# A change to a kernel

A Trainium2 kernel in raw Bass. Each change is traced through the code before it is run; then its result is given, and at the end why.

## The inputs

From the reference program:

~~~python
kernel_name = 'mk_seq_postln_d2_jaxref_r8_9a7290'
~~~

The reference program's inputs, by name, type and shape:

~~~text
L0_attn_hidden_states: float32 [8, 512, 128]
L0_attn_Wq: float32 [128, 1024]
L0_attn_Wk: float32 [128, 1024]
L0_attn_Wv: float32 [128, 1024]
L0_attn_Wo: float32 [1024, 128]
L0_attn_rel_bias_table: float32 [32, 16]
L0_ffn_gate_W: float32 [128, 8]
L0_ffn_gate_b: float32 [8]
L0_ffn_W1: float32 [8, 128, 256]
L0_ffn_b1: float32 [8, 256]
L0_ffn_W2: float32 [8, 256, 128]
L0_ffn_b2: float32 [8, 128]
L0_ffn_ln_gamma: float32 [128]
L0_ffn_ln_beta: float32 [128]
L1_attn_qkv_w: float32 [128, 384]
L1_attn_qkv_b: float32 [384]
L1_attn_qn_scale: float32 [8]
L1_attn_qn_bias: float32 [8]
L1_attn_kn_scale: float32 [8]
L1_attn_kn_bias: float32 [8]
L1_attn_ttt_gate: float32 [128, 512]
L1_attn_ttt_val: float32 [128, 512]
L1_attn_ttt_proj: float32 [512, 128]
L1_attn_proj_w: float32 [128, 128]
L1_attn_proj_b: float32 [128]
L1_ffn_norm_weight: float32 [128]
L1_ffn_router_weight: float32 [16, 128]
L1_ffn_router_bias: float32 [16]
L1_ffn_fc1_weight: float32 [16, 512, 128]
L1_ffn_fc1_bias: float32 [16, 512]
L1_ffn_fc2_weight: float32 [16, 128, 512]
L1_ffn_fc2_bias: float32 [16, 128]
~~~

## The kernel

This version passes the check below. Parts that the changes do not touch are left out, as marked.

~~~python
from contextlib import ExitStack
import math
import numpy as np
import concourse.bass as bass
from concourse import mybir
from concourse.alu_op_type import AluOpType as ALU
F32 = mybir.dt.float32
F32R = mybir.dt.float32r
BF16 = mybir.dt.bfloat16
I32 = mybir.dt.int32
U32 = mybir.dt.uint32
ACT = mybir.ActivationFunctionType
AX = mybir.AxisListType
P = 128
D = 128
BATCH, SEQ = 8, 512
N_TOK = BATCH * SEQ
TILES = N_TOK // P
# ... lines 19 to 32 left out
class Core:
# ... lines 34 to 37 left out
    def sem(self, name):
        self.n += 1
        self.semaphores.append(self.nc.alloc_semaphore(f"{name}_{self.n}"))
        return self.semaphores[-1]
# ... lines 42 to 45 left out
    def sb(self, stack, name, shape, dt=F32):
        self.n += 1
        return stack.enter_context(self.nc.sbuf_tensor(f"{name}_{self.n}", shape, dt))
# ... lines 49 to 51 left out
def prepare(core, ins, keep):
# ... lines 53 to 57 left out
    keep["x_in"] = x_in = core.sem("x_in")
    with ExitStack() as st:
# ... lines 60 to 64 left out
        names = ("b_in", "zeroed", "line_done", "line_copied", "line_out", "w_hi_ready")
        b_in, zeroed, line_done, line_copied, line_out, w_hi_ready = (core.sem(n) for n in names)
        w_in = [core.sem(f"w_in{i}") for i in range(3)]
# ... lines 68 to 79 left out
        def _(pool):
            pool.memset(ident[:, :], 0.0).then_inc(zeroed, 1)
            pool.wait_ge(zeroed, 1)
# ... lines 83 to 104 left out
def transpose_tokens(core, src, dst, ident):
    nc = core.nc
    with ExitStack() as st:
        bank = [core.ps(st, f"tt{i}", [P, 4, P]) for i in range(4)]
        turn_done, by_act, by_dve = core.sem("tt_done"), core.sem("tt_by_act"), core.sem("tt_by_dve")
# ... lines 110 to 128 left out
def transpose_parts(core, src, parts, ident):
    nc = core.nc
    hi, lo = parts
    with ExitStack() as st:
        bank = [core.ps(st, f"tp{i}", [P, 4, P]) for i in range(4)]
        turn_done, hi_ready, lo_ready = core.sem("tp_done"), core.sem("tp_hi"), core.sem("tp_lo")
# ... lines 135 to 155 left out
def attention(core, ins, keep):
# ... lines 157 to 161 left out
    PAIRS = HEADS // 2
    STEPS = PAIRS * BATCH
    GROUP = 4
    GW = GROUP * D_KV
    with ExitStack() as st:
# ... lines 167 to 184 left out
        (score_done, scored, exp_done, inv_ready, turn_done, turned_hi, turned_lo, ctx_done, ctx_ready,
         val_done, val_hi, val_lo, qk_done, qk_hi, qk_lo, staged, x_turned, x_hi, x_lo, sum_done, scaled_ready, added) = (core.sem(n) for n in names)
        block = st.enter_context(nc.Block())
        def steps_of(step):
            for s in range(STEPS + 2):
                step(s, s // PAIRS, s % PAIRS, s >= STEPS - PAIRS)
        bias_in, wo_in = [core.sem(f"bias_in{i}") for i in range(HEADS // 2)], core.sem("wo_in")
# ... lines 192 to 199 left out
        is_step = lambda s: 0 <= s < STEPS
        after = lambda s, n: s >= n
# ... lines 202 to 334 left out
        def _(act):
# ... lines 336 to 360 left out
            def exps(s, p, i, a):
                act.wait_ge(scored, 8 * s + 2 * i + a + 1)
                act.activation(prob[p][a][:, i, :], prob[p][a][:, i, :], ACT.Exp, bias=negmax[p][:, i, a:a + 1], scale=-1.0,
                               accum_out=total[p][:, i, a:a + 1]).then_inc(exp_done, 1)
# ... lines 365 to 402 left out
        def _(dve):
# ... lines 404 to 431 left out
            def scale_head(back, r, a):
# ... lines 433 to 436 left out
                dve.tensor_tensor(scaled[a][:, :, :], out_ps[:, :].rearrange("p (t d) -> p t d", t=QT),
                                  inv[r % 4][:, :, a:a + 1].to_broadcast([P, QT, D]), ALU.mult).then_inc(scaled_ready, 1)
# ... lines 439 to 480 left out
def layernorm(core, src, dst):
# ... lines 482 to 484 left out
    with ExitStack() as st:
# ... lines 486 to 488 left out
        summed, meaned, centred, last_centred, squared, var_ready, var_eps, std_ready, inv_ready, scaled = (core.sem("ln_" + n) for n in (
            "summed", "meaned", "centred", "last_centred", "squared", "var_ready", "var_eps", "std_ready", "inv_ready", "scaled"))
        block = st.enter_context(nc.Block())
        tiles = [slice(g * G, (g + 1) * G) for g in range(GROUPS)]
        wide = lambda v, g: v[:, tiles[g]].unsqueeze(2).to_broadcast([P, G, D])
        @block.vector
        def _(dve):
            for g in range(GROUPS):
                dve.tensor_reduce(tot[:, tiles[g]], src[:, tiles[g], :], AX.X, ALU.add).then_inc(summed, 1)
                dve.wait_ge(summed, g + 1)
# ... lines 499 to 546 left out
def gates_0(core, ins, keep):
    nc = core.nc
    xT, hot, top = keep["xT"], keep["hot"], keep["top"]
    with ExitStack() as st:
# ... lines 551 to 555 left out
        logits_done, did, exp_done, rank_ready = (core.sem(n) for n in ("logits_done", "did", "exp_done", "rank_ready"))
        block = st.enter_context(nc.Block())
        over = lambda v: v.unsqueeze(2).to_broadcast([P, TILES, E_0])
        along = lambda v: v[:, :].unsqueeze(1).to_broadcast([P, TILES, E_0])
# ... lines 560 to 576 left out
            def then(instruction):
                done[0] += 1
                instruction.then_inc(did, 1)
                dve.wait_ge(did, done[0])
# ... lines 581 to 601 left out
def places_0(core, keep):
# ... lines 603 to 605 left out
    with ExitStack() as st:
        ones, before = core.sb(st, "ones", [P, P]), core.sb(st, "before", [P, P])
# ... lines 608 to 619 left out
        ones_ready, const_ready, counted, did, tiled, weighed, turned_back = (core.sem(n) for n in (
            "ones_ready", "const_ready", "counted", "did", "tiled", "weighed", "turned_back"))
# ... lines 622 to 624 left out
        def _(pool):
# ... lines 626 to 637 left out
            for i in range(R):
                pool.wait_ge(tiled, i + 1)
                pool.tensor_tensor(what[i][:, :, 1, :], in_tile[i][:, :, :], top[:, i, :].unsqueeze(2).to_broadcast([P, TILES, S]),
                                   ALU.mult).then_inc(weighed, 1)
        @block.tensor
        def _(pe):
# ... lines 644 to 646 left out
            pe.matmul(total_ps[:, :, :, :].rearrange("p i t e -> p (i t e)"), ones[:, :],
                      hot[:, :, :, :].rearrange("p i t e -> p (i t e)"), start=True, stop=True).then_inc(counted, 1)
# ... lines 649 to 657 left out
        def _(dve):
            n = 0
            def then(instruction):
                nonlocal n
                n += 1
                instruction.then_inc(did, 1)
                dve.wait_ge(did, n)
            by_expert = lambda v: v[:, :, :, :].rearrange("p i t e -> p i e t")
            apart = lambda v: v[:, :, :].rearrange("p (i e) t -> p i e t", i=R)
            then(dve.memset(carry_t[:, :, 1:], 1.0))
            dve.wait_ge(counted, 1)
            then(dve.tensor_copy(apart(total), by_expert(total_ps)))
            dve.wait_ge(const_ready, CONSTS)
            then(dve.tensor_tensor_scan(flat(run[:, :, :]), flat(carry_t[:, :, :]), flat(total[:, :, :]), 0.0, ALU.mult, ALU.add))
            then(dve.tensor_scalar(groups_i[:, :, :], apart(run)[:, :, :, TILES - 1], float(PAIR * P - 1), None, ALU.add))
# ... lines 673 to 677 left out
            then(dve.scalar_tensor_tensor(slot[:, :, :], flat(base[:, :, :]).unsqueeze(2).to_broadcast([P, R * E_0, TILES]), float(PAIR * P),
                                          slot[:, :, :], ALU.mult, ALU.add))
            then(dve.tensor_tensor(apart(slot), apart(slot), by_expert(before_ps), ALU.add))
            then(dve.tensor_tensor(apart(slot), apart(slot), by_expert(hot), ALU.mult))
# ... lines 682 to 688 left out
            for i in range(R):
                then(dve.tensor_tensor(in_tile[i][:, :, :], high[:, i, :].unsqueeze(2).to_broadcast([P, TILES, S]),
                                       tile_no[:, :].unsqueeze(1).to_broadcast([P, TILES, S]), ALU.is_equal))
                dve.tensor_tensor(in_lane[i][:, :, :], low[:, i, :].unsqueeze(2).to_broadcast([P, TILES, P]),
                                  lane[:, :].unsqueeze(1).to_broadcast([P, TILES, P]), ALU.is_equal).then_inc(tiled, 1)
                if i:
                    dve.wait_ge(turned_back, 2 * i)
                dve.tensor_tensor(what[i][:, :, 0, :], in_tile[i][:, :, :], value[i].unsqueeze(2).to_broadcast([P, TILES, S]),
                                  ALU.mult).then_inc(turned_back, 1)
            for i in range(R):
                then(dve.tensor_tensor(owned[:, i, :, :], upto[:, i, :].unsqueeze(1).to_broadcast([P, K, E_0]),
                                       tile_no[:, 0:K].unsqueeze(2).to_broadcast([P, K, E_0]), ALU.is_le))
            then(dve.tensor_reduce(owner[:, :, :], owned[:, :, :, :], AX.X, ALU.add))
            then(dve.tensor_scalar(expert[:, :, :], owner[:, :, :], float(E_0 - 1), None, ALU.min))
# ... lines 703 to 707 left out
def experts_0(core, keep, i):
# ... lines 709 to 715 left out
    with ExitStack() as st:
# ... lines 717 to 724 left out
        (one_ready, ids_ready, x_turned, x_ready, rest_ready, h_done, hs_ready, h_turned, hT_ready, y_done, y_ready, row_ready) = (core.sem(n) for n in names)
        gathered, sent = [core.sem(f"gathered{j}") for j in range(RING)], [core.sem(f"sent{j}") for j in range(RING)]
# ... lines 727 to 822 left out
        def _(dve):
            if i == 0:
                dve.wait_ge(keep["w_in"], 96)
            def step(n, p):
                m, q = n - 1, (p - 1) % 2
                if live(m):
# ... lines 829 to 832 left out
                    dve.tensor_tensor(hs[q][:, :, :], h_ps[q][:, :].rearrange("p (g h) -> p g h", g=G),
                                      b1[:, bass.ds(e, 1), :].to_broadcast([P, G, H_0]), ALU.add).then_inc(hs_ready, 1)
                m, q, r = n - 3, (p - 1) % 2, (p - 3) % RING
                if live(m):
# ... lines 837 to 840 left out
                    dve.tensor_tensor(y[q][:, :, :], y_ps[q][:, 0:G * D].rearrange("p (g d) -> p g d", g=G),
                                      b2[:, bass.ds(e, 1), :].to_broadcast([P, G, D]), ALU.add).then_inc(y_ready, 1)
# ... lines 843 to 863 left out
def finish_0(core, keep, gamma, beta):
# ... lines 865 to 867 left out
    with ExitStack() as st:
# ... lines 869 to 872 left out
        did, finished = core.sem("fdid"), core.sem("finished")
        fetched = [core.sem(f"fetched{g}") for g in range(GROUPS)]
        centred, squared, var_ready, rooted, inv_ready = ([core.sem(f"{n}{i}") for i in range(2)] for n in (
# ... lines 876 to 878 left out
        by_token = lambda v, g: v[:, tiles[g]].unsqueeze(2).to_broadcast([P, G, D])
        along = lambda v, n: v[:, :].unsqueeze(1).to_broadcast([P, n, D])
# ... lines 881 to 888 left out
            def then(instruction):
                nonlocal n
                n += 1
                instruction.then_inc(did, 1)
                dve.wait_ge(did, n)
# ... lines 894 to 946 left out
def ffn_0(core, ins, keep):
# ... lines 948 to 952 left out
    with ExitStack() as st:
# ... lines 954 to 960 left out
        keep["w_in"], keep["x_out"] = w_in, x_out = core.sem("w_in"), core.sem("x_out")
        keep["gw"], keep["gb"], keep["g_in"] = gw, gb, g_in = core.sb(st, "gw", [P, E_0]), core.sb(st, "gb", [P, E_0]), core.sem("g_in")
# ... lines 963 to 989 left out
def qkv(core, ins, keep):
# ... lines 991 to 993 left out
    with ExitStack() as st:
# ... lines 995 to 1001 left out
        laid, mm_done, biased, squared, summed, rooted, did_a, did_b = (core.sem(n) for n in (
            "laid", "mm_done", "biased", "squared", "summed", "rooted", "did_a", "did_b"))
        eps_done, inv_ready, v_biased = (core.sem(n) for n in ("eps_done", "inv_ready", "v_biased"))
        v_done, v_copied = core.sem("v_done"), core.sem("v_copied")
        block = st.enter_context(nc.Block())
        group = lambda g: slice(g * G, (g + 1) * G)
        def finish(eng, g, did):
            heads = qk[:, group(g), :].rearrange("p t (h d) -> p (t h) d", d=HD)
            wide = lambda v: v[:, group(g), :].rearrange("p t h -> p (t h)").unsqueeze(2).to_broadcast([P, G * 2 * TTT_HEADS, HD])
            eng.wait_ge(inv_ready, g + 1)
            eng.tensor_tensor(heads, heads, wide(inv), ALU.mult).then_inc(did, 1)
            for k, (other, op) in enumerate(((scale, ALU.mult), (shift, ALU.add))):
                eng.wait_ge(did, 3 * (g // 2) + k + 1)
                eng.tensor_tensor(qk[:, group(g), :], qk[:, group(g), :], other[:, :].unsqueeze(1).to_broadcast([P, G, 2 * D]), op).then_inc(did, 1)
# ... lines 1016 to 1028 left out
        def _(dve):
            dve.wait_ge(p_in, 96)
            for g in range(GROUPS + 2):
# ... lines 1032 to 1042 left out
                if 0 <= k < GROUPS:
                    dve.wait_ge(squared, k + 1)
                    dve.tensor_reduce(norm[:, group(k), :], sq[k % 2][:, :, :].rearrange("p t (h d) -> p t h d", d=HD),
                                      AX.X, ALU.add).then_inc(summed, 1)
# ... lines 1047 to 1051 left out
        def _(act):
            for g in range(GROUPS + 1):
                if g < GROUPS:
                    act.wait_ge(biased, G * (g + 1))
                    if g >= 2:
                        act.wait_ge(summed, g - 1)
# ... lines 1058 to 1061 left out
                if g >= 1:
                    act.wait_ge(summed, g)
                    act.activation(norm[:, group(g - 1), :], norm[:, group(g - 1), :], ACT.Sqrt).then_inc(rooted, 1)
        @block.gpsimd
        def _(pool):
            pool.wait_ge(p_in, 96)
            for i, wide in enumerate((scale, shift, scale, shift)):
                half = wide[:, (i // 2) * D:(i // 2 + 1) * D].rearrange("p (h d) -> p h d", d=HD)
                pool.tensor_copy(half, small[:, i, :].unsqueeze(1).to_broadcast([P, TTT_HEADS, HD])).then_inc(laid, 1)
            pool.wait_ge(laid, 4)
            for g in range(GROUPS):
                pool.wait_ge(v_copied, g + 1)
                pool.tensor_tensor(v[:, group(g), :], v[:, group(g), :],
                                   b[:, 2 * D:].unsqueeze(1).to_broadcast([P, G, D]), ALU.add).then_inc(v_biased, 1)
# ... lines 1076 to 1079 left out
def ttt_grads(core, keep, grad_ps):
# ... lines 1081 to 1085 left out
    with ExitStack() as st:
        sb = lambda name, shape: [core.sb(st, f"{name}{i}", shape) for i in range(2)]
# ... lines 1088 to 1098 left out
        (kT_staged, k_staged, u_done, v_done, sg_ready, v_copied, s_ready, h_ready, c_ready, slope_ready, w_ready,
         h_turned, hT_ready, pred_done, dp_ready, dp_turned, dpT_ready, dh_done, du_ready, dv_ready,
         dwp_done, dwg_done, dwv_done, dpT_hi, w_hi, w_lo) = (core.sem(n) for n in names)
# ... lines 1102 to 1245 left out
def newton_schulz(core, keep, grad_ps):
# ... lines 1247 to 1251 left out
    assert NS_ITERS == 5
    with ExitStack() as st:
# ... lines 1254 to 1269 left out
        (copied, squared, totals, rooted, eps_done, inv_ready, turned, const_ready, updated,
         a_done, a_ready, t_ready, aa_done, b_ready, ba_done, ba_ready,
         a2_done, a2_ready, t2_ready, aa2_done, b2_ready, g_done, g_ready,
         x_done, xT_done, x_ready, xT_ready) = (core.sem(n) for n in names)
# ... lines 1274 to 1276 left out
        PAIRS = 2
        nth = lambda r, m: M * r + m + 1
        @block.scalar
        def _(act):
            for m in range(M):
                act.activation(first[m], x_ps[m], ACT.Copy, scale=grad_scale).then_inc(copied, 1)
            for m in range(M):
# ... lines 1284 to 1286 left out
                act.activation(sq[:, :], first[m], ACT.Square, accum_out=part[:, m:m + 1]).then_inc(squared, 1)
# ... lines 1288 to 1398 left out
def ttt_output(core, ins, keep):
    nc = core.nc
    x, qT, wpT = (keep[k] for k in ("x", "q_parts", "projT"))
    with ExitStack() as st:
# ... lines 1403 to 1405 left out
        w_hi, w_lo = core.sem("ow_hi"), core.sem("ow_lo")
# ... lines 1407 to 1412 left out
        p_in, fused, fuse_copied, biased, u_done, sg_ready, s_ready, h_ready, o_done, added = (core.sem(n) for n in (
# ... lines 1414 to 1420 left out
        def _(pool):
            pool.wait_ge(p_in, 32)
            pool.tensor_tensor(x[:, :, :], x[:, :, :], pb[:, :].unsqueeze(1).to_broadcast([P, TILES, D]), ALU.add).then_inc(biased, 1)
# ... lines 1424 to 1495 left out
def ttt_layer(core, ins, keep):
    nc = core.nc
    with ExitStack() as st:
# ... lines 1499 to 1502 left out
        w_in, ones_ready, proj_turned, proj_copied = (core.sem(n) for n in ("w_in", "ones_ready", "proj_turned", "proj_copied"))
        keep["qkv_w"], keep["qkv_b"] = core.sb(st, "qkv_w", [P, 3 * D]), core.sb(st, "qkv_b", [P, 3 * D])
        keep["small"] = core.sb(st, "small", [P, 4, HD])
        keep["p_in"] = p_in = core.sem("p_in")
# ... lines 1507 to 1546 left out
E_1, F_1 = 16, 512
FC = F_1 // P
# ... lines 1549 to 1553 left out
ACC_W = D + 4
def route_1(core, ins, keep):
    nc = core.nc
    x, xT, rows, by_expert, ident = (keep[k] for k in ("x", "xT", "rows", "by_expert", "ident"))
    with ExitStack() as st:
# ... lines 1559 to 1562 left out
        r_in, squared, summed, did, rooted, by_pool = (core.sem(n) for n in ("r_in", "squared", "summed", "did", "rooted", "by_pool"))
        with ExitStack() as ph:
# ... lines 1565 to 1571 left out
            def _(act):
                for g in range(4):
                    if g >= 2:
                        act.wait_ge(summed, g - 1)
# ... lines 1576 to 1578 left out
            def scale(eng, groups, did, n):
                for g in groups:
                    eng.tensor_tensor(xn[:, group(g), :], x[:, group(g), :], inv[:, group(g)].unsqueeze(2).to_broadcast([P, G, D]), ALU.mult).then_inc(did, 1)
                    n += 1
                    eng.wait_ge(did, n)
                    eng.tensor_tensor(xn[:, group(g), :], xn[:, group(g), :], nw[:, :].unsqueeze(1).to_broadcast([P, G, D]), ALU.mult).then_inc(did, 1)
# ... lines 1585 to 1587 left out
            @block.vector
            def _(dve):
                for g in range(4):
                    dve.wait_ge(squared, g + 1)
                    dve.tensor_reduce(ms[:, group(g)], sq[g % 2][:, :, :], AX.X, ALU.add).then_inc(summed, 1)
                dve.wait_ge(summed, 4)
                dve.tensor_scalar(ms[:, :], ms[:, :], 1.0 / D, LN_EPS, ALU.mult, ALU.add).then_inc(did, 1)
                dve.wait_ge(rooted, 1)
                dve.reciprocal(inv[:, :], ms[:, :]).then_inc(did, 1)
                dve.wait_ge(did, 2)
                dve.wait_ge(r_in, 16)
                scale(dve, range(0, 3), did, 2)
            @block.gpsimd
            def _(pool):
                pool.wait_ge(did, 2)
                pool.wait_ge(r_in, 16)
                scale(pool, range(3, 4), by_pool, 0)
        transpose_tokens(core, xn, xT, ident)
        rw, rwT = core.sb(st, "rw", [E_1, D]), core.sb(st, "rwT", [P, E_1])
        rb_col = core.sb(st, "rb_col", [E_1, 1])
        wide = core.sb(st, "wide", [E_1, CHUNKS, SEQ])
        m, r = core.sb(st, "m", [P, TILES]), core.sb(st, "r", [P, TILES])
        w = core.sb(st, "w", [P, TILES, E_1])
        turn_ps = core.ps(st, "turn_ps", [P, E_1])
        logit_ps = core.ps(st, "logit_ps", [P, TILES, E_1])
        wide_ps = [core.ps(st, f"wide_ps{i}", [E_1, SEQ]) for i in range(2)]
        w_in, turned, copied, logits_done, wide_done, wide_ready, spread, did2, exp_done = (core.sem(n) for n in (
            "w_in", "turned", "copied", "logits_done", "wide_done", "wide_ready", "spread", "did2", "exp_done"))
        block = st.enter_context(nc.Block())
        @block.sync
        def _(sp):
            sp.dma_start(rw[:, :], ins["L1_ffn_router_weight"]).then_inc(w_in, 16)
            sp.dma_start(rb_col[:, :], ins["L1_ffn_router_bias"].rearrange("(e a) -> e a", a=1)).then_inc(w_in, 16)
            for c in range(CHUNKS):
                sp.wait_ge(wide_ready, c + 1)
                sp.dma_start(by_expert[c * E_1:(c + 1) * E_1, :], wide[:, c, :]).then_inc(spread, 16)
            sp.wait_ge(spread, 16 * CHUNKS)
        @block.tensor
        def _(pe):
            pe.wait_ge(w_in, 32)
            pe.transpose(turn_ps[:, :], rw[:, :], ident[0:E_1, 0:E_1]).then_inc(turned, 1)
            pe.wait_ge(copied, 1)
            for c in range(CHUNKS + 1):
                if c < CHUNKS:
                    if c >= 2:
                        pe.wait_ge(wide_ready, c - 1)
                    pe.matmul(wide_ps[c % 2][:, :], rwT[:, :], xT[:, c * SEQ:(c + 1) * SEQ], start=True, stop=True).then_inc(wide_done, 1)
                if c >= 1:
                    pe.wait_ge(wide_ready, c)
                    for k in range(4):
                        mm = pe.transpose(logit_ps[:, 4 * (c - 1) + k, :], wide[:, c - 1, k * P:(k + 1) * P], ident[0:E_1, 0:E_1])
            mm.then_inc(logits_done, 1)
        @block.scalar
        def _(act):
            act.wait_ge(turned, 1)
            act.copy(rwT[:, :], turn_ps[:, :]).then_inc(copied, 1)
            for c in range(CHUNKS):
                act.wait_ge(wide_done, c + 1)
                act.activation(wide[:, c, :], wide_ps[c % 2][:, :], ACT.Identity, bias=rb_col[:, 0:1]).then_inc(wide_ready, 1)
            act.wait_ge(did2, 2)
            act.activation(w[:, :, :], w[:, :, :], ACT.Exp).then_inc(exp_done, 1)
        @block.vector
        def _(dve):
            done = [0]
            def then(instruction):
                done[0] += 1
                instruction.then_inc(did2, 1)
                dve.wait_ge(did2, done[0])
            over = lambda v: v[:, :].unsqueeze(2).to_broadcast([P, TILES, E_1])
            dve.wait_ge(logits_done, 1)
            then(dve.tensor_reduce(m[:, :], logit_ps[:, :, :], AX.X, ALU.max))
            then(dve.tensor_tensor(w[:, :, :], logit_ps[:, :, :], over(m), ALU.subtract))
            dve.wait_ge(exp_done, 1)
            then(dve.tensor_reduce(m[:, :], w[:, :, :], AX.X, ALU.add))
            then(dve.reciprocal(r[:, :], m[:, :]))
            then(dve.tensor_tensor(rows[:, :, D:ROW_W], w[:, :, :], over(r), ALU.mult))
def choose_1(core, ins, keep):
    nc = core.nc
    by_expert, slots, ident = keep["by_expert"], keep["slots"], keep["ident"]
    BITS = 31
# ... lines 1668 to 1683 stand in the diff
            block = ph.enter_context(nc.Block())
            @block.sync
            def _(sp):
                sp.dma_start(b1_rows[:, :], ins["L1_ffn_fc1_bias"].rearrange("e (c p) -> (e c) p", p=P)).then_inc(b1_in, 16)
                sp.dma_start(keep["rows_dram"].rearrange("(t p) w -> p t w", p=P), rows[:, :, :]).then_inc(rows_out, 16)
                for e in range(W_RING):
                    sp.dma_start(keep["ew1"][e][:, :, :], ins["L1_ffn_fc1_weight"][e, :, :].rearrange("(c p) d -> p c d", p=P)).then_inc(w_in[e], 16)
                    sp.dma_start(keep["ew2"][e][:, :], ins["L1_ffn_fc2_weight"][e, :, :]).then_inc(w_in[e], 16)
                sp.dma_start(b2_all[:, :], ins["L1_ffn_fc2_bias"].rearrange("e d -> (e d)").partition_broadcast(P)).then_inc(b2_in, 16)
            @block.scalar
            def _(act):
                act.wait_ge(b_turned, 1)
                act.copy(b1_all[:, :], b_ps[:, :]).then_inc(b_ready, 1)
# ... lines 1697 to 1705 stand in the diff
                def then(instruction):
                    nonlocal n
                    n += 1
                    instruction.then_inc(did, 1)
                    dve.wait_ge(did, n)
# ... lines 1711 to 1745 stand in the diff
        sel_total = core.sb(st, "sel_total", [P, 1])
        slot_i, hi_i, lo_i = i32("slot_i", [P, SEQ]), i32("hi_i", [P, SEQ]), i32("lo_i", [P, SEQ])
        hi, lo = core.sb(st, "hi", [P, SEQ]), core.sb(st, "lo", [P, SEQ])
        digits = core.sb(st, "digits", [P, 2, TILES, E_1])
        digit_ps = [core.ps(st, f"digit_ps{i}", [P, 4, P]) for i in range(2)]
        before_ready, sel_did, offs_done, turned, digits_ready = (core.sem(n) for n in ("before_ready", "sel_did", "offs_done", "turned", "digits_ready"))
        ones_ready = core.sem("ones_ready")
        with ExitStack() as ph:
            block = ph.enter_context(nc.Block())
            @block.gpsimd
            def _(pool):
                pool.affine_select(out=before[:, :], in_=same[:, :], compare_op=ALU.is_gt, fill=0.0, base=0,
                                   pattern=[[1, P]], channel_multiplier=-1).then_inc(before_ready, 1)
                pool.memset(ones[:, :], 1.0).then_inc(ones_ready, 1)
            @block.vector
            def _(dve):
                n = 0
                def then(instruction):
                    nonlocal n
                    n += 1
                    instruction.then_inc(sel_did, 1)
                    dve.wait_ge(sel_did, n)
                t = fixed[:, :].bitcast(F32)
                then(dve.tensor_scalar(above[:, :], by_expert[:, :], t, 0.0, ALU.is_gt, ALU.add, accum_out=totals[:, 0:1]))
                then(dve.tensor_scalar(level[:, :], by_expert[:, :], t, 0.0, ALU.is_equal, ALU.add, accum_out=totals[:, 1:2]))
                dve.wait_ge(ones_ready, 1)
                then(dve.tensor_tensor_scan(run[:, :], ones[:, :], level[:, :], 0.0, ALU.mult, ALU.add))
                dve.wait_ge(offs_done, 1)
                then(dve.tensor_scalar(room[:, 0:1], sum_ps[:, 1:2], -1.0, float(CAP), ALU.mult, ALU.add))
                then(dve.tensor_tensor(room[:, 1:2], room[:, 0:1], sum_ps[:, 2:3], ALU.subtract))
                then(dve.scalar_tensor_tensor(level[:, :], run[:, :], room[:, 1:2], level[:, :], ALU.is_le, ALU.mult))
                then(dve.tensor_tensor(above[:, :], above[:, :], level[:, :], ALU.add))
                then(dve.tensor_tensor_scan(run[:, :], ones[:, :], above[:, :], 0.0, ALU.mult, ALU.add))
                then(dve.tensor_copy(sel_total[:, :], run[:, SEQ - 1:SEQ]))
                dve.wait_ge(offs_done, 2)
                then(dve.tensor_copy(offset[:, :], sum_ps[:, 3:4]))
                then(dve.scalar_tensor_tensor(run[:, :], run[:, :], offset[:, :], above[:, :], ALU.add, ALU.mult))
                then(dve.tensor_scalar(slot_i[:, :], run[:, :], -1.0, None, ALU.add))
                then(dve.tensor_single_scalar(hi_i[:, :], slot_i[:, :], 4, ALU.arith_shift_right))
                then(dve.tensor_single_scalar(lo_i[:, :], slot_i[:, :], 15, ALU.bitwise_and))
                then(dve.tensor_copy(hi[:, :], hi_i[:, :]))
                then(dve.tensor_copy(lo[:, :], lo_i[:, :]))
                for i in range(2):
                    dve.wait_ge(turned, i + 1)
                    dve.tensor_copy(digits[:, i, :, :].rearrange("p (s c) e -> p c s e", c=4),
                                    digit_ps[i][:, :, :].rearrange("p c (s e) -> p c s e", e=E_1)).then_inc(digits_ready, 1)
            @block.tensor
            def _(pe):
                pe.wait_ge(before_ready, 1)
                pe.wait_ge(sel_did, 2)
                pe.matmul(sum_ps[:, 1:2], same[:, :], totals[:, 0:1], start=True, stop=True)
                pe.matmul(sum_ps[:, 2:3], before[:, :], totals[:, 1:2], start=True, stop=True).then_inc(offs_done, 1)
                pe.wait_ge(sel_did, 9)
                pe.matmul(sum_ps[:, 3:4], before[:, :], sel_total[:, :], start=True, stop=True).then_inc(offs_done, 1)
                for i, src in enumerate((hi, lo)):
                    pe.wait_ge(sel_did, 15 + i)
                    for c in range(4):
                        mm = pe.transpose(digit_ps[i][:, c, :], src[:, c * P:(c + 1) * P], ident[:, :])
                    mm.then_inc(turned, 1)
        G = 8
        H = [core.sb(st, f"H{i}", [P, G, E_1, 16]) for i in range(2)]
        L = [core.sb(st, f"L{i}", [P, G, E_1, 16]) for i in range(2)]
        nums, token = core.sb(st, "nums", [P, 16]), core.sb(st, "token", [P, TILES])
        diag, mod8, pair = core.sb(st, "diag", [P, 8]), core.sb(st, "mod8", [P, 8]), core.sb(st, "pair", [P, 16])
        p_i, p_hi = i32("p_i", [P, 16]), i32("p_hi", [P, 16])
        found = [core.sb(st, f"found{g}", [P, 8, 16]) for g in range(2)]
        index = [core.sb(st, f"index{g}", [P, 16]) for g in range(2)]
        spread = [core.sb(st, f"spread{g}", [P, 8, 16]) for g in range(2)]
        token_ps = [core.ps(st, f"token_ps{g}", [P, 8, 16]) for g in range(2)]
        slot_ps = core.ps(st, "slot_ps", [P, E_1 * HALVES])
        tables, h_ready, l_ready, weighed, part_done, slots_done, masks = (core.sem(n) for n in (
            "tables", "h_ready", "l_ready", "weighed", "part_done", "slots_done", "masks"))
        block = st.enter_context(nc.Block())
        ROUNDS = TILES // G
        nums_wide = nums[:, :].unsqueeze(1).to_broadcast([P, G * E_1, 16])
        @block.gpsimd
        def _(pool):
            pool.iota(nums[:, :], pattern=[[1, 16]], base=0, channel_multiplier=0, allow_small_or_imprecise_dtypes=True).then_inc(tables, 1)
            pool.iota(token[:, :], pattern=[[P, TILES]], base=0, channel_multiplier=1, allow_small_or_imprecise_dtypes=True).then_inc(tables, 1)
            pool.iota(p_i[:, :], pattern=[[0, 16]], base=0, channel_multiplier=1).then_inc(tables, 1)
# ... lines 1826 to 1835 left out
        def _(dve):
            dve.wait_ge(tables, 3)
            n = 0
            def then(instruction):
                nonlocal n
                n += 1
                instruction.then_inc(masks, 1)
                dve.wait_ge(masks, n)
            for r in range(ROUNDS):
                if r >= 2:
                    dve.wait_ge(part_done, r - 1)
                dig = digits[:, 1, r * G:(r + 1) * G, :].rearrange("p t e -> p (t e)").unsqueeze(2).to_broadcast([P, G * E_1, 16])
                dve.tensor_tensor(L[r % 2][:, :, :, :].rearrange("p t e n -> p (t e) n"), dig, nums_wide, ALU.is_equal).then_inc(l_ready, 1)
                dig = digits[:, 0, r * G:(r + 1) * G, :].rearrange("p t e -> p (t e)").unsqueeze(2).to_broadcast([P, G * E_1, 16])
# ... lines 1850 to 1857 left out
            for g in range(2):
                then(dve.tensor_tensor(found[g][:, :, :], token_ps[g][:, :, :], diag[:, :].unsqueeze(2).to_broadcast([P, 8, 16]), ALU.mult))
                then(dve.tensor_reduce(index[g][:, :], found[g][:, :, :].rearrange("p e l -> p l e"), AX.X, ALU.add))
                then(dve.tensor_tensor(spread[g][:, :, :], index[g][:, :].unsqueeze(1).to_broadcast([P, 8, 16]),
                                       mod8[:, :].unsqueeze(2).to_broadcast([P, 8, 16]), ALU.mult))
# ... lines 1863 to 1880 left out
def experts_1(core, ins, keep):
    nc = core.nc
    slots, ident, b1_all, b2_all = (keep[k] for k in ("slots", "ident", "b1_all", "b2_all"))
    rows_dram, acc_dram = keep["rows_dram"], keep["acc_dram"]
    w1, w2, w_in = keep["ew1"], keep["ew2"], keep["w_in"]
    with ExitStack() as st:
        ring = lambda name, shape, k: [core.sb(st, f"{name}{i}", shape) for i in range(k)]
        w1T, w2T = ring("w1T", [P, FC, P], 2), ring("w2T", [P, FC, D], 3)
        xe, gate = ring("xe", [P, HALVES, ROW_W], RING), ring("gate", [P, HALVES], RING)
        xeT, hT, y = ring("xeT", [P, CAP], 2), ring("ehT", [P, FC, CAP], 2), ring("ey", [P, HALVES, ACC_W], RING)
        w_ps = [core.ps(st, f"w_ps{i}", [P, FC, P]) for i in range(2)]
# ... lines 1892 to 1896 left out
        (pads, w_turned, w1_ready, w2_ready, gate_ready, x_turned, x_ready, h_done, h_ready,
         y_done, y_biased, y_ready, g_ready, scattered) = (core.sem(n) for n in names)
        gathered = [core.sem(f"gathered{i}") for i in range(RING)]
# ... lines 1900 to 1910 left out
        def _(pool):
# ... lines 1912 to 1920 left out
            def scatter(m):
                if m == 0:
                    pool.wait_ge(keep["acc_cleared"], 16)
# ... lines 1924 to 1928 left out
                for a in range(HALVES):
                    k = HALVES * m + a
                    pool.indirect_dma_start(out=acc_dram, out_offset=bass.IndirectOffsetOnAxis(ap=slots[:, k:k + 1], axis=0),
# ... lines 1932 to 1935 left out
            for i in range(RING):
                pool.memset(y[i][:, :, D + 1:ACC_W], 0.0).then_inc(pads, 1)
# ... lines 1938 to 1943 left out
        def _(pe):
            def turn_weights(n):
# ... lines 1946 to 1949 left out
                for c in range(FC):
# ... lines 1951 to 1954 left out
                for c in range(FC):
# ... lines 1956 to 1964 left out
            def first_layer(n):
                pe.wait_ge(x_ready, n + 1)
                pe.wait_ge(w1_ready, n + 1)
                for c in range(FC):
# ... lines 1969 to 1973 left out
            def second_layer(m):
# ... lines 1975 to 1978 left out
                for a in range(HALVES):
                    for c in range(FC):
                        mm = pe.matmul(y_ps[m % 2][:, a, :], hT[m % 2][:, c, a * P:(a + 1) * P], w2T[m % 3][:, c, :], start=(c == 0), stop=(c == FC - 1))
# ... lines 1982 to 1993 left out
        def _(act):
# ... lines 1995 to 2001 left out
            for n in range(E_1):
# ... lines 2003 to 2006 left out
                for c in range(FC):
                    act.wait_ge(h_done, 2 * n + c // 2 + 1)
                    g = act.activation(hT[n % 2][:, c, :], h_ps[c // 2][:, c % 2, :], ACT.Gelu, bias=b1_all[:, FC * n + c:FC * n + c + 1])
# ... lines 2010 to 2012 left out
        def _(dve):
# ... lines 2014 to 2025 left out
            def finish(m):
# ... lines 2027 to 2030 left out
                dve.tensor_copy(y[r][:, :, D:D + 1], gate[r][:, :].unsqueeze(2)).then_inc(g_ready, 1)
                dve.wait_ge(y_done, m + 1)
                dve.tensor_tensor(y[r][:, :, 0:D], y_ps[m % 2][:, :, :], b2_all[:, m * D:(m + 1) * D].unsqueeze(1).to_broadcast([P, HALVES, D]),
                                  ALU.add).then_inc(y_biased, 1)
                dve.wait_ge(y_biased, m + 1)
                dve.tensor_tensor(y[r][:, :, 0:D], y[r][:, :, 0:D], gate[r][:, :].unsqueeze(2).to_broadcast([P, HALVES, D]), ALU.mult).then_inc(y_ready, 1)
# ... lines 2037 to 2045 left out
def combine_1(core, keep):
    nc = core.nc
    x, acc_dram = keep["x"], keep["acc_dram"]
    with ExitStack() as st:
        acc = core.sb(st, "acc", [P, TILES, ACC_W])
        idle, inv = core.sb(st, "idle", [P, TILES]), core.sb(st, "cinv", [P, TILES])
        acc_in, did = core.sem("acc_in"), core.sem("cdid")
        block = st.enter_context(nc.Block())
        @block.sync
        def _(sp):
            sp.dma_start(acc[:, :, :], acc_dram.rearrange("(t p) w -> p t w", p=P)).then_inc(acc_in, 16)
        @block.vector
        def _(dve):
# ... lines 2059 to 2066 left out
            dve.tensor_tensor(acc[:, :, 0:D], acc[:, :, 0:D], inv[:, :].unsqueeze(2).to_broadcast([P, TILES, D]), ALU.mult).then_inc(did, 1)
# ... lines 2068 to 2070 left out
def ffn_1(core, ins, keep):
    nc = core.nc
    keep["rows_dram"] = nc.dram_tensor("rows_dram", [N_TOK, ROW_W], F32, kind="Internal").ap()
    keep["acc_dram"] = nc.dram_tensor("acc_dram", [N_TOK, ACC_W], F32, kind="Internal").ap()
    with ExitStack() as st:
        keep["rows"] = core.sb(st, "rows", [P, TILES, ROW_W])
        keep["slots"] = core.sb(st, "slots", [P, E_1 * HALVES], U32)
        keep["b1_all"], keep["b2_all"] = core.sb(st, "b1_all", [P, E_1 * FC]), core.sb(st, "b2_all", [P, E_1 * D])
        keep["ew1"], keep["ew2"] = ([core.sb(st, f"{n}{i}", shape) for i in range(W_RING)] for n, shape in (("ew1", [P, FC, D]), ("ew2", [P, F_1])))
        with ExitStack() as ph:
            keep["by_expert"] = core.sb(ph, "by_expert", [P, SEQ])
            route_1(core, ins, keep)
            core.end_of_phase()
            for name in ("rows_out", "acc_cleared", "b2_in", "b_ready"):
                keep[name] = core.sem(name)
            keep["w_in"] = [core.sem(f"w_in{i}") for i in range(W_RING)]
# ... lines 2087 to 2090 left out
def store_out(core, src, out):
    nc = core.nc
    with ExitStack() as st:
        out_sent = core.sem("out_sent")
# ... lines 2095 to 2099 left out
def build(nc, ins, out, stop="all"):
    core = Core(nc)
    with ExitStack() as st:
        keep = {
            "x": core.sb(st, "x", [P, TILES, D]),
            "ident": core.sb(st, "ident", [P, P]),
            "bias_line": nc.dram_tensor("bias_line", [HEADS, 2 * SEQ], F32, kind="Internal").ap(),
# ... lines 2107 to 2138 left out
~~~

## The check

Each version is built for the chip and then run in the instruction-level simulator with its race detector on. The run must end, and the outputs must be finite and agree with the reference within bounds. A version can fail by a data race, a semaphore race, a deadlock, NaN or inf, wrong values, a read of memory that it has not written, or a refusal by the build. The simulator fills memory that was never written with NaN and refuses most reads of bytes that still belong to an earlier tile.

## Change 1, to the kernel above

~~~diff
--- before.py
+++ after.py
@@ -1668,16 +1668,16 @@
     with ExitStack() as st:
         i32 = lambda name, shape: core.sb(st, name, shape, I32)
         diff, same, before = i32("diff", [P, P]), core.sb(st, "same", [P, P]), core.sb(st, "before", [P, P])
+        same_r = core.sb(st, "same_r", [P, P], F32R)
         junk = core.sb(st, "junk", [P, SEQ])
-        count = core.sb(st, "count", [P, 1])
-        fixed, trial, flip, bit_i = (i32(n, [P, 1]) for n in ("fixed", "trial", "flip", "bit_i"))
-        bit_f, sign = core.sb(st, "bit_f", [P, 1]), core.sb(st, "sign", [P, 1])
+        count = core.sb(st, "count", [P, 2], F32R)
+        fixed, trial, flip, other = (i32(n, [P, 1]) for n in ("fixed", "trial", "flip", "other"))
+        sign = core.sb(st, "sign", [P, 1])
         sum_ps = core.ps(st, "sum_ps", [P, 4])
-        consts, summed, did = (core.sem(n) for n in ("consts", "summed", "did"))
-        FIRST, START, STEPS = 3, 8, 6
+        consts, same_ready, counted, summed, did = (core.sem(n) for n in ("consts", "same_ready", "counted", "summed", "did"))
         rows, b1_all, b2_all = (keep[k] for k in ("rows", "b1_all", "b2_all"))
         rows_out, acc_cleared, b2_in, w_in, b_ready = (keep[k] for k in ("rows_out", "acc_cleared", "b2_in", "w_in", "b_ready"))
-        zero, b1_rows = core.sb(st, "zero", [P, TILES, ACC_W]), core.sb(st, "b1_rows", [E_1 * FC, P])
+        zero, b1_rows = core.sb(st, "zero", [P, ACC_W]), core.sb(st, "b1_rows", [E_1 * FC, P])
         zeroed, b1_in, b_turned = (core.sem(n) for n in ("zeroed", "b1_in", "b_turned"))
         with ExitStack() as ph:
             b_ps = core.ps(ph, "b_ps", [P, E_1 * FC])
@@ -1697,9 +1697,10 @@
             @block.gpsimd
             def _(pool):
                 pool.iota(diff[:, :], pattern=[[-1, P]], base=P, channel_multiplier=1).then_inc(consts, 1)
-                pool.memset(zero[:, :, :], 0.0).then_inc(zeroed, 1)
+                pool.memset(zero[:, :], 0.0).then_inc(zeroed, 1)
                 pool.wait_ge(zeroed, 1)
-                pool.dma_start(keep["acc_dram"].rearrange("(t p) w -> p t w", p=P), zero[:, :, :]).then_inc(acc_cleared, 16)
+                pool.dma_start(keep["acc_dram"].rearrange("(t p) w -> p t w", p=P),
+                               zero[:, :].unsqueeze(1).to_broadcast([P, TILES, ACC_W])).then_inc(acc_cleared, 16)
             @block.vector
             def _(dve):
                 n = 0
@@ -1711,35 +1712,35 @@
                 dve.wait_ge(consts, 1)
                 then(dve.tensor_single_scalar(diff[:, :], diff[:, :], E_1 - 1, ALU.bitwise_and))
                 then(dve.tensor_scalar(same[:, :], diff[:, :], 0.0, None, ALU.is_equal))
-                then(dve.tensor_scalar(junk[:, :], by_expert[:, :], 0.0, 0.0, ALU.is_ge, ALU.add, accum_out=count[:, :]))
-                assert n == FIRST
+                dve.tensor_copy(count[:, :], same[:, 0:2]).then_inc(same_ready, 1)
+                dve.tensor_copy(same_r[:, :], same[:, :]).then_inc(same_ready, 1)
+                def count_from(threshold):
+                    dve.tensor_scalar(junk[:, :], by_expert[:, :], threshold, 0.0, ALU.is_ge, ALU.add, accum_out=count[:, 0:1]).then_inc(counted, 1)
+                dve.wait_ge(same_ready, 2)
+                count_from(0.0)
                 dve.wait_ge(summed, 1)
                 then(dve.tensor_scalar(sign[:, :], sum_ps[:, 0:1], float(CAP), -1.0, ALU.is_lt, ALU.mult))
                 then(dve.tensor_copy(fixed[:, :], sign[:, :]))
-                then(dve.memset(bit_f[:, :], float(1 << (BITS - 1))))
-                then(dve.tensor_copy(bit_i[:, :], bit_f[:, :]))
-                then(dve.tensor_tensor(trial[:, :], fixed[:, :], bit_i[:, :], ALU.bitwise_xor))
-                assert n == START
+                then(dve.tensor_single_scalar(trial[:, :], fixed[:, :], 1 << (BITS - 1), ALU.bitwise_xor))
                 for bit in range(BITS - 1, -1, -1):
-                    then(dve.tensor_scalar(junk[:, :], by_expert[:, :], trial[:, :].bitcast(F32), 0.0, ALU.is_ge, ALU.add, accum_out=count[:, :]))
+                    count_from(trial[:, :].bitcast(F32))
+                    if bit < BITS - 1:
+                        then(dve.tensor_tensor(fixed[:, :], fixed[:, :], flip[:, :], ALU.bitwise_xor))
                     if bit:
-                        then(dve.memset(bit_f[:, :], float(1 << (bit - 1))))
-                        then(dve.tensor_copy(bit_i[:, :], bit_f[:, :]))
+                        then(dve.tensor_single_scalar(other[:, :], fixed[:, :], 1 << (bit - 1), ALU.bitwise_xor))
                     dve.wait_ge(summed, BITS - bit + 1)
                     then(dve.tensor_scalar(flip[:, :], sum_ps[:, 0:1], float(CAP), float(1 << bit), ALU.is_ge, ALU.mult))
-                    then(dve.tensor_tensor(fixed[:, :], fixed[:, :], flip[:, :], ALU.bitwise_xor))
                     if bit:
-                        then(dve.tensor_tensor(trial[:, :], fixed[:, :], bit_i[:, :], ALU.bitwise_xor))
+                        then(dve.tensor_tensor(trial[:, :], other[:, :], flip[:, :], ALU.bitwise_xor))
+                then(dve.tensor_tensor(fixed[:, :], fixed[:, :], flip[:, :], ALU.bitwise_xor))
             @block.tensor
             def _(pe):
-                pe.wait_ge(did, FIRST)
-                pe.matmul(sum_ps[:, 0:1], same[:, :], count[:, :], start=True, stop=True).then_inc(summed, 1)
-                for r in range(BITS):
+                for r in range(BITS + 1):
                     if r == BITS // 2:
                         pe.wait_ge(b1_in, 16)
                         pe.transpose(b_ps[:, :], b1_rows[:, :], ident[0:E_1 * FC, 0:E_1 * FC]).then_inc(b_turned, 1)
-                    pe.wait_ge(did, START + STEPS * r + 1)
-                    pe.matmul(sum_ps[:, 0:1], same[:, :], count[:, :], start=True, stop=True).then_inc(summed, 1)
+                    pe.wait_ge(counted, r + 1)
+                    pe.matmul(sum_ps[:, 0:2], same_r[:, :], count[:, :], start=True, stop=True).then_inc(summed, 1)
         above, level, run = (core.sb(st, n, [P, SEQ]) for n in ("above", "level", "run"))
         ones = core.sb(st, "ones_row", [P, SEQ])
         totals, room, offset = core.sb(st, "totals", [P, 2]), core.sb(st, "room", [P, 2]), core.sb(st, "offset", [P, 1])
~~~

### Trace

1. The diff in order, without judgement.
 - Declarations: `same_r` [P,P] F32R is added; `count` becomes [P,2] F32R. `bit_f` and `bit_i` go, `other` int32 [P,1] comes.
 - Semaphores `same_ready` and `counted` are added; constants `FIRST`, `START`, `STEPS` are removed.
 - `zero` shrinks from [P,TILES,ACC_W] to [P,ACC_W]; its memset and the DMA into `acc_dram` change, the source now being a broadcast.
 - Vector: two copies seed `count` and `same_r`; `count_from` increments `counted`; the xor order in the bit loop changes and one xor is added after it.
 - Tensor: one loop of BITS+1 trips waits on `counted` and writes `sum_ps[:, 0:2]`.

2. Removed names. Does a printed line still use `bit_i`, `bit_f` or the constants? The vector and tensor bodies of this phase are printed in full and use none. Later phases use `did`-like semaphores of their own (`sel_did`, `masks`). The old `wait_ge(did, FIRST)` and `wait_ge(did, START + STEPS * r + 1)` are gone together with the numbering they relied on. `did` now serves only `then`, which counts itself with n.

3. The clearing DMA. `zero[:, :].unsqueeze(1).to_broadcast([P, TILES, ACC_W])` gives 128 partitions, a step of 0 with count 32, then 132 contiguous fp32. The destination, `"(t p) w -> p t w"`, is 128 x 32 x 132, so the shapes agree. The partition dimension stays dim 0. A DMA source may repeat; only a destination naming an element twice is dangerous, as the Trainium skill's DMA page puts it, and each `acc_dram` element is named once. The memset covers all 132 columns, and `pool.wait_ge(zeroed, 1)` precedes the DMA. Runs are 528 bytes, 32 per partition, no cast is made, and the queue is GpSimd.
 Is `zero` still alive while the DMA reads it? It belongs to the function's outer stack `st`, not to `ph`. The last lines of `choose_1` are left out; any wait on `acc_cleared` before release cannot be seen. The diff does not move the release, and the buffer only gets smaller. This remains a small open risk.

4. Start of the vector stream. `then(... same ...)` waits for `same` to finish. Next come `tensor_copy(count[:, :], same[:, 0:2])` and `tensor_copy(same_r[:, :], same[:, :])`, each incrementing `same_ready`. They write disjoint tensors and both read finished `same`, so no wait is needed between them. Then `dve.wait_ge(same_ready, 2)` needs both increments. Only afterwards does `count_from(0.0)` overwrite `count[:, 0:1]`, so the write-after-write on column 0 is ordered. Column 1 holds same[:, 1], a 0 or 1, and is written before any matmul reads it. No NaN enters through it.

5. First trips by hand, BITS = 31.
 - `count_from(0.0)`: counted 1. PE r=0 passes `wait_ge(counted, 1)`, issues the matmul, summed 1. DVE passes `wait_ge(summed, 1)`, writes sign, then fixed, then trial = fixed ^ 2^30.
 - bit 30: counted 2; no fixed update; other = fixed ^ 2^29; the wait is summed >= 31-30+1 = 2, which PE r=1 supplies. flip = 2^30 or 0, trial = other ^ flip.
 - bit 29: counted 3; fixed ^= flip(30); other = fixed ^ 2^28; wait summed 3; new flip; trial.
 Old code tested fixed ^ flip(30) ^ 2^29 at bit 29, and the new trial is the same value.

6. Middle and last trips. For bit 15, counted is 17, r = 16, and the wait is summed >= 17. PE meets the b1 transpose at r == 15, before waiting for counted 16; it waits on `b1_in`, whose DMA is the first on sync and depends on nothing from PE. No cycle forms, and `b_ps` is a separate PSUM tensor from `sum_ps`.
 For bit 0, counted is 32, fixed ^= flip(1), `other` is skipped, the wait is summed >= 32, and PE r=31 gives 32. After the loop fixed ^= flip(0). Total matmuls 32, total counts 32. The last flip is folded in exactly once, and none twice.

7. Hazards inside the loop. Might the in-flight count read `trial` while it is rewritten? `trial` is written only after the `summed` wait, which follows the matmul, which follows the completed count. `fixed`, `flip` and `other` are not operands of the count; every write of them goes through `then`, so the same-engine stale read does not arise, nor a write before an earlier read. `junk` and `count[:, 0:1]` are rewritten only after the preceding `summed` wait, so PE has finished reading `count`.
 The accumulator output is an instruction of its own on the vector engine. Does `counted` mark its landing? The increment sits on the `tensor_scalar` with `accum_out`, as the old `did` increment did before PE read the old `count`, and PE consumes it through a semaphore rather than by queue order.

8. PSUM. The matmul now writes columns 0 and 1 of the `sum_ps` bank. DVE reads column 0 in `flip`, waits through `then`, and only later issues the next count that releases PE. So PE write and DVE read never overlap on that bank. Column 1 is scratch here; the next phase writes `sum_ps[:, 1:2]` with `start=True` before reading it, and column 3 likewise. Each matmul starts its own group with no later accumulation, so cleared bits do no harm.

9. Numbers and dtypes. `same_r` holds 0 or 1, and the count is at most SEQ = 512, so reduced multiplication precision loses nothing. Both operands are F32R, each written under that dtype: a copy for `same_r`, a copy and the accumulator for `count`. Moving width is 2, output fp32 in PSUM, one bank. Could the builder refuse an F32R `accum_out` as low precision? It is a 4-byte float type; the Trainium skill does not say, so this stays the main build risk.

10. The xor immediates. `tensor_single_scalar(..., 1 << (BITS - 1), ALU.bitwise_xor)` gives 2^30, then down to 2^0. In raw-bit mode an immediate is a 32-bit pattern (vector operand page of the Trainium skill). All values fit int32 and are exact even as fp32 on the way. The printed `bitwise_and` with 15 on `lo_i`, including values of -1, shows integer immediates reaching int32 operands as integers. With fixed = -1 the xor yields 0xBFFFFFFF, as the tensor form did.

11. Space: `same_r` adds 512 bytes and `zero` frees 16,368, so the allocation falls.

12. Weighing. No ordering fault, wrong count or wrong search value is found. The riskiest new access is PE's read of `count` and `same_r`, closed by `dve.wait_ge(same_ready, 2)` followed by `pe.wait_ge(counted, r + 1)`. What remains is a possible refusal of the F32R accumulator output and the unseen end of `zero`'s lifetime. The forecast is a pass.

Verdict before the run: it passes the check (chance of passing: 84 in 100).

### Result

The version passed the check. It also gave the right result on a Trainium2 chip.

## Why change 1 passed

A near version read memory that it had not written, or went out of bounds:

~~~text
RuntimeError: Attempt to read data for sbuf tensor count_801 (id: 405) accessed memory that's potentially conflicting with
  - rsq1_750 (line 48, 
~~~

From that version to this one:

~~~diff
--- before.py
+++ after.py
@@ -1713,8 +1713,9 @@
                 then(dve.tensor_single_scalar(diff[:, :], diff[:, :], E_1 - 1, ALU.bitwise_and))
                 then(dve.tensor_scalar(same[:, :], diff[:, :], 0.0, None, ALU.is_equal))
+                dve.tensor_copy(count[:, :], same[:, 0:2]).then_inc(same_ready, 1)
                 dve.tensor_copy(same_r[:, :], same[:, :]).then_inc(same_ready, 1)
                 def count_from(threshold):
                     dve.tensor_scalar(junk[:, :], by_expert[:, :], threshold, 0.0, ALU.is_ge, ALU.add, accum_out=count[:, 0:1]).then_inc(counted, 1)
-                dve.wait_ge(same_ready, 1)
+                dve.wait_ge(same_ready, 2)
                 count_from(0.0)
                 dve.wait_ge(summed, 1)
~~~

The change widens `count` to `[P, 2]` and the matmul reads all of it: `pe.matmul(sum_ps[:, 0:2], same_r[:, :], count[:, :], ...)`. `count_from` writes only `count[:, 0:1]`, through `accum_out`. Column 1 is written by one line alone, `dve.tensor_copy(count[:, :], same[:, 0:2])`. Since `dve.wait_ge(same_ready, 2)` needs both copies, the seed and `same_r` have landed before the first `count_from`, and `pe.wait_ge(counted, r + 1)` keeps PE behind that. Column 1 then holds 0 or 1, and its sum lands in `sum_ps[:, 1:2]`, which the next phase rewrites with `start=True` before reading.

The near version lacks that copy and waits for `same_ready` 1. Its message reports a read of `count_801` touching memory that conflicts with `rsq1_750`, probably an earlier tensor of the same bytes. The reader is not named; likely it is the first matmul, at column 1. The rule comes from the check: most reads of bytes still belonging to an earlier tile are refused.

The search itself holds: 32 counts, 32 matmuls, trial equal to `fixed ^ flip ^ next bit`, and the last flip folded in once after the loop.

The trace in hindsight. Step 4 decided it: it names column 1, its writer and the wait for 2; step 12 ranks that read of `count` as the riskiest. Recounted: bit 15 gives counted 17, r = 16 and summed 17; the transpose comes at r = 15 before counted 16; bit 0 gives 32 and 32; `zero` goes from 16,896 to 528 bytes, freeing 16,368. Step 3 rested on the left-out end of `choose_1` for the life of `zero`. Step 7 leaned on the old code for the accumulator's increment, and step 9 guessed about an F32R `accum_out`. The simulator pass settles the F32R doubt for the build and shows no race over `zero`; the reported chip run gave the right result too.

To carry over. When a matmul operand is widened while the loop still writes only its old column, find the write that fills the added column and the wait that puts it before the first read.
